# A change to a kernel

A Trainium2 kernel in raw Bass. Each change is traced through the code before it is run; then its result is given, and at the end why.

## The inputs

From the reference program:

~~~python
kernel_name = 'mk_prb_d1_jaxref_r4_49d362'
~~~

The reference program's inputs, by name, type and shape:

~~~text
L0_attn_x: float32 [4, 512, 512]
L0_attn_Win: float32 [2048, 512]
L0_attn_Wconv: float32 [1024, 1, 4]
L0_attn_bconv: float32 [1024]
L0_attn_Wx: float32 [160, 1024]
L0_attn_Wdt: float32 [1024, 128]
L0_attn_bdt: float32 [1024]
L0_attn_Wout: float32 [512, 1024]
L0_attn_A_log: float32 [1024, 16]
L0_attn_D: float32 [1024]
L0_ffn_w_gating: float32 [2, 512, 2048]
L0_ffn_w_linear: float32 [2048, 512]
~~~

## The kernel

This version passes the check below. Parts that the changes do not touch are left out, as marked.

~~~python
from contextlib import ExitStack
# ... lines 2 to 7 stand in the diff
ALU = mybir.AluOpType
ACT = mybir.ActivationFunctionType
P = 128
B, L, H = 4, 512, 512
DI, N, TAPS, R = 1024, 16, 4, 128
HID = 2048
T = B * L
HT = H // P
LT = L // P
KU = DI // P
EPS = 1e-5
FP8_MAX = 240.0
Z_CAP = 30.0
C_TAP, C_BCONV, C_BDT, C_D, NCOL = 0, 4, 5, 6, 7
CHUNK = 2048
CHUNKS = (2 * H // P * HID + HID // P * H) // CHUNK
# ... lines 24 to 30 stand in the diff
FFN_UNITS, MOST = len(HIDS), max(HIDS)
GATE = {4: 8, 5: 0, 6: 8, 7: 4}
OUT_A = {4: 12, 5: 10, 6: 0, 7: 0}
OUT_A_ADDED = {(5, 6): 0, (6, 5): 1, (6, 9): 2, (7, 9): 3}
LIN = {4: (), 5: ((0, 6),), 6: ((1, 4), (2, 12)), 7: ((3, 8),)}
# ... lines 36 to 38 left out
def build(nc, x, xT, win_hs, win_gate, wdt, wx, cols, alog, wffn, wout, outT):
    dram = [nc.dram_tensor(name, shape, dt, kind="Internal").ap() for name, shape, dt in (
        ("xnT_d", [B, P, HT * L], F32), ("xn8_d", [B, P, HT * L], U8), ("unit_d", [B * KU, P, 3 * L], F32),
        ("bc_d", [B, 2 * N, L], F32), ("w8_d", [CHUNKS, P, CHUNK], U8))]
# ... lines 43 to 51 stand in the diff
            return ctx.enter_context(nc.sbuf_tensor(name, shape, dt))
        def ps(name, shape):
# ... lines 54 to 79 stand in the diff
        bc_ps = ps("bc_ps", [P, L])
        z_bank = [ps("z_ps", [P, L]), dt_ps, bc_ps]
        ident_zero, ident_ready = sem("ident_zero"), sem("ident_ready")
        const_loaded, alog_loaded, neg_a_ready = sem("const_loaded"), sem("alog_loaded"), sem("neg_a_ready")
        x_loaded, x_rest_loaded = sem("x_loaded"), sem("x_rest_loaded")
# ... lines 85 to 158 stand in the diff
            links = [0]
            def link(ins, base=0):
                links[0] += 1
                ins.then_inc(dve_done, 1)
# ... lines 163 to 169 stand in the diff
                link(ins)
                var, dev, r, step = (a[:, first:last] for a in (vare, sd, rstd, newton))
                nc.vector.tensor_scalar(var, moments[:, first:last, 1], EPS, None, ALU.add).then_inc(var_ready, 1)
                dve.wait_ge(sd_ready, n)
                link(nc.vector.reciprocal(r, dev))
                link(nc.vector.tensor_tensor(step, r, r, ALU.mult))
# ... lines 176 to 200 stand in the diff
                    for back in range(1, TAPS):
                        ins = nc.vector.scalar_tensor_tensor(
                            out=conv[:, k % 2, back:L], in0=proj[k % 3][:, 0:L - back],
                            scalar=cols_sb[:, k, C_TAP + TAPS - 1 - back:C_TAP + TAPS - back],
                            in1=conv[:, k % 2, back:L], op0=ALU.mult, op1=ALU.add)
# ... lines 206 to 221 stand in the diff
                    if k >= 3:
                        dve.wait_ge(dt_ready, b * KU + k - 2 + KU)
                    nc.vector.tensor_scalar(soft[:, k % 3, :], z_bank[k % 3][:, :], cols_sb[:, k, C_BDT:C_BDT + 1], Z_CAP,
                                            ALU.add, ALU.min).then_inc(z_ready, 1)
                capped(0)
# ... lines 227 to 238 stand in the diff
                for h in range(first, last):
# ... lines 240 to 260 stand in the diff
                        act.wait_ge(hs_ready, b * KU + k - 1)
                    nc.scalar.activation(conv[:, k % 2, :], proj[k % 3][:, :], ACT.Identity,
                                         bias=cols_sb[:, k, C_BCONV:C_BCONV + 1],
                                         scale=cols_sb[:, k, C_TAP + TAPS - 1:C_TAP + TAPS]).then_inc(tap_ready, 1)
                def silu(k):
                    act.wait_ge(conv_ready, b * KU + k + 1)
                    act.wait_ge(du_ready, b * KU + k + 1)
# ... lines 268 to 273 stand in the diff
                    nc.scalar.activation(hsd[:, k % 2, :], hs[:, k, :], ACT.Copy,
                                         scale=cols_sb[:, k, C_D:C_D + 1]).then_inc(hsd_ready, 1)
# ... lines 276 to 299 stand in the diff
                for h in range(first, last):
# ... lines 301 to 349 stand in the diff
        for c in range(4):
            pieces[1 + after + c].append((name, h, c))
    if k < FFN_UNITS:
        for i in range(2 * HIDS[k]):
# ... lines 354 to 360 left out
        for h, after in LIN[k]:
# ... lines 362 to 364 left out
def bank_plan():
# ... lines 366 to 369 left out
                order.append((k, "back", 0))
            order += [(k, name, h) for name, h, c in pieces if c == 0]
    plan = {}
    for n, group in enumerate(order):
# ... lines 374 to 380 stand in the diff
        def sb(name, shape, dt=F32):
            return ctx.enter_context(nc.sbuf_tensor(name, shape, dt))
        def ps(name, shape):
# ... lines 384 to 391 stand in the diff
        xn8 = sb("xn8_b", [P, HT, L], U8)
        wout_sb = sb("wout_sb", [P, KU, H])
        wlin = sb("wlin", [P, HID // P, H], U8)
        wffn = sb("wffn", [P, 2, MOST, HT, 2, P], U8)
        y2 = sb("y2", [P, KU, L])
        sg = sb("sg", [P, 2, L])
        dbu = sb("dbu", [P, SLOTS, L])
        early = sb("early", [P, EARLY, L])
        prod = sb("prod", [P, PRODS, L])
        gate_bf = sb("gate_bf", [P, MOST, L], BF16)
        up_bf = sb("up_bf", [P, MOST, L], BF16)
        act8 = sb("act8", [P, HID // P, L], U8)
        ffn_bf = sb("ffn_bf", [P, L], BF16)
        acc = sb("acc", [P, HT, L])
        y_t = sb("y_t", [P, L])
        da = [ps(f"da{i}", [P, L]) for i in range(SLOTS)]
# ... lines 408 to 414 stand in the diff
        wffn_loaded = [sem(f"wffn_loaded{i}") for i in range(2)]
        xnT_loaded, xn8_loaded = sem("xnT_loaded"), sem("xn8_loaded")
        acc_loaded = [sem(f"acc_loaded{h}") for h in range(HT)]
        out_stored = [sem(f"out_stored{h}") for h in range(HT)]
        da_ready, dbu_ready, scanned = sem("da_ready"), sem("dbu_ready"), sem("scanned")
        prod_ready, prod_used = sem("prod_ready"), sem("prod_used")
        y_t_ready, back_mm, y2_ready = sem("y_t_ready"), sem("back_mm"), sem("y2_ready")
        gate_mm, sg_ready = sem("gate_mm"), sem("sg_ready")
        ffn_mm, ffn_copied, gelu_ready = sem("ffn_mm"), sem("ffn_copied"), sem("gelu_ready")
        act_bf_ready, act8_ready = sem("act_bf_ready"), sem("act8_ready")
        lin_mm, lin_copied, lin_added = sem("lin_mm"), sem("lin_copied"), sem("lin_added")
        out_a_mm, out_a_added = sem("out_a_mm"), sem("out_a_added")
        out_b_mm, out_b_added = sem("out_b_mm"), sem("out_b_added")
        waited = sem("waited_b")
        block = ctx.enter_context(nc.Block())
# ... lines 430 to 433 left out
        def bank_read(b, k, name, at):
            if name == "ffn":
                return ffn_copied, ffn_groups(b, k) + at + 1
# ... lines 437 to 442 left out
            return {"lin": lin_copied, "out_a": out_a_added}[name], b * HT + at + 1
        def unit_loads(b, k):
            return b * (16 * KU // 2) + 16 * (k // 2) + 16
        def run_units(eng, body):
            for k in range(HT):
                body(0, k, True)
            with eng.Fori(0, B - 1) as b:
                for k in range(HT, KU):
                    body(b, k, False)
                for k in range(HT):
                    body(b + 1, k, False)
            for k in range(HT, KU):
                body(B - 1, k, False)
        def row(tensor, n):
            return tensor[bass.ds(n, 1), :, :].rearrange("o p n -> p (o n)")
        @block.sync
        def _(sp):
            def wait(semaphore, value):
                sp.wait_ge(semaphore, value)
                sp.sem_inc(waited, 1)
            def load_unit(u, slot):
                sp.dma_start(unit[:, slot, :, :].rearrange("p w l -> p (w l)"), row(unit_d, u)).then_inc(unit_loaded[slot], 16)
            def load_wgate(k):
# ... lines 466 to 472 stand in the diff
                    tile = sum(HIDS[:k]) + j
                    sp.dma_start(wffn[:, k % 2, j, :, :, :].rearrange("p h s c -> p (h s c)"),
                                 w8_d[tile // 2, :, tile % 2 * (CHUNK // 2):(tile % 2 + 1) * (CHUNK // 2)]).then_inc(wffn_loaded[k % 2], 16)
            def load_xnT(b):
                sp.dma_start(xnT[:, :, :].rearrange("p k l -> p (k l)"), row(xnT_d, b)).then_inc(xnT_loaded, 16)
            def load_xn8(b):
                sp.dma_start(xn8[:, :, :].rearrange("p k l -> p (k l)"), row(xn8_d, b)).then_inc(xn8_loaded, 16)
            def load_acc(b, h):
                sp.dma_start(acc[:, h, :], xT[h * P:(h + 1) * P, bass.ds(b * L, L)]).then_inc(acc_loaded[h], 16)
            def store_out(b, h):
# ... lines 483 to 494 stand in the diff
                    load_xnT(0)
            load_unit(1, 1)
            load_wgate(1)
            load_wffn(1)
            sp.dma_start(wlin[:, :, :].rearrange("p (c k) h -> p c (k h)", c=4),
                         w8_d[HID // P // 2:CHUNKS, :, :].rearrange("c p n -> p c n")).then_inc(const_loaded, 16)
            sp.dma_start(wout_sb[:, :, :], wout).then_inc(const_loaded, 16)
            for h in range(HT):
                load_acc(0, h)
            def loads(b, k, opening):
                u = b * KU + k
                last_batch = isinstance(b, int) and not opening
                if not (opening and k == 0) and not (last_batch and k == KU - 1):
                    wait(da_ready, u * N)
                    wait(dbu_ready, u * N)
                    wait(prod_used, u * N - N + 1 + PRODS)
                    load_unit(u + 1, (k + 1) % 2)
                    wait(gate_mm, u)
                    load_wgate((k + 1) % KU)
                if k < FFN_UNITS - 1 and not (opening and k == 0):
                    wait(ffn_mm, ffn_groups(b, k))
# ... lines 516 to 550 left out
        def _(act):
# ... lines 552 to 554 left out
            def body(b, k, opening):
# ... lines 556 to 558 left out
                for n in range(N):
                    if n == EARLY and not first:
                        act.wait_ge(gate_mm, u)
                        nc.scalar.activation(sg[:, before % 2, :], mm[plan[(before, "gate", 0)][0]][:, :], ACT.Silu).then_inc(sg_ready, 1)
                        if before < FFN_UNITS:
                            act.wait_ge(ffn_copied, ffn_groups(b, k))
                            tiles = gate_bf[:, 0:HIDS[before], :]
# ... lines 566 to 576 left out
                    if k < FFN_UNITS and 0 <= n - 6 < 2 * HIDS[k]:
# ... lines 578 to 581 left out
                        nc.scalar.activation((gate_bf, up_bf)[s][:, j, :], mm[plan[(k, "ffn", n - 6)][0]][:, :],
                                             ACT.Copy).then_inc(ffn_copied, 1)
                    if (k, n) in LIN_COPIED:
# ... lines 585 to 587 left out
                        nc.scalar.activation(ffn_bf[:, :], mm[plan[(LIN_MADE[h], "lin", h)][0]][:, :], ACT.Copy).then_inc(lin_copied, 1)
            nc.scalar.preload_act_table_set("natural_log_exp_and_others")
            run_units(act, body)
            act.wait_ge(gate_mm, B * KU)
            nc.scalar.activation(sg[:, (KU - 1) % 2, :], mm[plan[(KU - 1, "gate", 0)][0]][:, :], ACT.Silu).then_inc(sg_ready, 1)
            sum_of(B * KU - 1)
        @block.gpsimd
        def _(pool):
# ... lines 596 to 599 left out
            def body(b, k, opening):
                u = b * KU + k
                for n in range(N):
                    if n == 0:
                        pool.wait_ge(unit_loaded[k % 2], unit_loads(b, k))
                    if k == 0 and n % NS == 0:
# ... lines 606 to 612 stand in the diff
                        add_lin(b - 1, HT - 1)
            pool.sem_inc(lin_added, 1)
            run_units(pool, body)
            add_lin(B - 1, HT - 1)
        @block.vector
        def _(dve):
            def times_c(b, k, n):
                u = b * KU + k
                dve.wait_ge(scanned, u * N + n + 1)
# ... lines 622 to 628 stand in the diff
                nc.vector.tensor_tensor(y2[:, k, :], bank[:, :], sg[:, k % 2, :], ALU.mult).then_inc(y2_ready, 1)
            def add_first_half(b, h):
                dve.wait_ge(acc_loaded[h], b * 16 + 16)
                dve.wait_ge(out_a_mm, b * HT + h + 1)
                nc.vector.tensor_tensor(acc[:, h, :], mm[plan[(HT + h, "out_a", h)][0]][:, :], acc[:, h, :],
                                        ALU.add).then_inc(out_a_added, 1)
            def add_second_half(b, h, bank):
                dve.wait_ge(out_b_mm, b * HT + h + 1)
                dve.wait_ge(lin_added, b * HT + h + 2)
                nc.vector.tensor_tensor(acc[:, h, :], bank[:, :], acc[:, h, :], ALU.add).then_inc(out_b_added, 1)
            def body(b, k, opening):
                u = b * KU + k
                first = opening and k == 0
                for n in range(N):
                    dve.wait_ge(da_ready, u * N + n + 1)
                    dve.wait_ge(dbu_ready, u * N + n + 1)
                    if n < EARLY and not (first and n < SLOTS):
                        dve.wait_ge(prod_ready, u * N - SLOTS + n + 1)
                    nc.vector.tensor_tensor_scan(da[n % SLOTS][:, :], da[n % SLOTS][:, :] if n >= EARLY else early[:, n, :], dbu[:, n % SLOTS, :], 0.0,
                                                 ALU.mult, ALU.add).then_inc(scanned, 1)
                    if n > 0:
                        times_c(b, k, n - 1)
                    elif k > 0:
                        times_c(b, k - 1, N - 1)
                    elif not opening:
                        times_c(b - 1, KU - 1, N - 1)
                    if n == 3 and 1 <= k < HT and not opening:
                        add_second_half(b - 1, k - 1, mm[plan[(k - 1, "out_b", k - 1)][0]])
                    if n == 4 and 1 <= k <= FFN_UNITS:
                        tiles = gate_bf[:, 0:HIDS[k - 1], :]
                        dve.wait_ge(gelu_ready, b * FFN_UNITS + k)
                        nc.vector.tensor_tensor(tiles, tiles, up_bf[:, 0:HIDS[k - 1], :], ALU.mult).then_inc(act_bf_ready, 1)
                    if n == 5 and 1 <= k <= FFN_UNITS:
                        dve.wait_ge(act_bf_ready, b * FFN_UNITS + k)
                        dve.sem_inc(waited, 1)
                        nc.vector.tensor_scalar(act8[:, sum(HIDS[:k - 1]):sum(HIDS[:k]), :].bitcast(FP8), gate_bf[:, 0:HIDS[k - 1], :],
                                                FP8_MAX, -FP8_MAX, ALU.min, ALU.max, saturate=False).then_inc(act8_ready, 1)
                    if n == 6 and not first:
                        gated(u - 1, (k - 1) % KU, mm[plan[(k, "back", 0)][0]])
                    if (k, n) in OUT_A_ADDED:
                        add_first_half(b, OUT_A_ADDED[k, n])
                    if n == N - 1 and k == HT - 1 and not opening:
                        add_second_half(b - 1, k, mm[plan[(k, "out_b", k)][0]])
# ... lines 672 to 677 left out
        def _(pe):
            def back(u, bank):
                pe.wait_ge(y_t_ready, u + 1)
                for t in range(LT):
                    ins = nc.tensor.transpose(bank[:, t * P:(t + 1) * P], y_t[:, t * P:(t + 1) * P], ident[:, :])
# ... lines 683 to 686 left out
            def take_bank(b, k, group, opening):
                bank, befores = plan[(k,) + group]
# ... lines 689 to 695 left out
            def beside(b, k, piece, opening):
# ... lines 697 to 699 left out
                if name == "ffn":
# ... lines 701 to 705 left out
                    bank = take_bank(b, k, (name, h), opening)
                    pe.sem_inc(waited, 1)
                    for f in range(HT):
                        ins = nc.tensor.matmul(bank[:, :], wffn[:, k % 2, j, f, s, :].bitcast(FP8), xn8[:, f, :].bitcast(FP8),
# ... lines 710 to 714 left out
                bank = group_bank[name]
                if name == "gate":
# ... lines 717 to 720 left out
                    ins = nc.tensor.matmul(bank[:, :], wgate[:, k % 2, c * P:(c + 1) * P], xnT[:, c, :],
                                           start=(c == 0), stop=(c == 3))
                    done = gate_mm
                elif name == "lin":
# ... lines 725 to 728 left out
                    for i in range(4 * c, 4 * c + 4):
                        ins = nc.tensor.matmul(bank[:, :], wlin[:, i, h * P:(h + 1) * P].bitcast(FP8), act8[:, i, :].bitcast(FP8),
                                               start=(i == 0), stop=(i == HID // P - 1))
                    done = lin_mm
                elif name == "out_a":
# ... lines 734 to 736 left out
                    ins = project_out(bank, h, c, 0)
                    done = out_a_mm
                else:
                    if c == 0:
                        pe.wait_ge(y2_ready, b * KU)
                    ins = project_out(bank, h, KU // 2 + c, KU // 2)
# ... lines 743 to 745 left out
            def body(b, k, opening):
                u = b * KU + k
                first = opening and k == 0
                before, *after = pe_pieces(k)
                for piece in before:
                    beside(b, k, piece, opening)
                pe.wait_ge(unit_loaded[k % 2], unit_loads(b, k))
                if not first:
                    pe.wait_ge(y_t_ready, u)
                for t in range(LT):
                    nc.tensor.matmul(yT[:, t * P:(t + 1) * P], unit[:, k % 2, 2, t * P:(t + 1) * P], ident[:, :],
                                     start=(t == 0), stop=False, is_transpose=True, skip_group_check=True)
                if not first:
                    back(u - 1, take_bank(b, k, ("back", 0), opening))
                for n, pieces in enumerate(after):
                    pe.wait_ge(prod_ready, u * N + n + 1)
                    for t in range(LT):
                        ins = nc.tensor.matmul(yT[:, t * P:(t + 1) * P], prod[:, n % PRODS, t * P:(t + 1) * P], ident[:, :],
                                               start=False, stop=(n == N - 1), is_transpose=True, skip_group_check=True)
                    ins.then_inc(prod_used, 1)
                    for piece in pieces:
                        beside(b, k, piece, opening)
# ... lines 768 to 775 left out
            for h in range(HT):
# ... lines 777 to 780 left out
                for c in range(KU // 2, KU):
                    ins = project_out(mm[(h + 1) % 3], h, c, KU // 2)
                ins.then_inc(out_b_mm, 1)
def kernel(L0_attn_x, L0_attn_Win, L0_attn_Wconv, L0_attn_bconv, L0_attn_Wx, L0_attn_Wdt, L0_attn_bdt,
# ... lines 785 to 790 left out
    win_hs = win[0].transpose(3, 0, 2, 1).reshape(P, KU, HT * P)
    win_gate = win[1].transpose(0, 3, 2, 1).reshape(KU, P, HT * P)
    wdt = np.asarray(L0_attn_Wdt).T
    wx = np.asarray(L0_attn_Wx).reshape(R + 2 * N, KU, P).transpose(2, 1, 0)
    columns = [np.asarray(L0_attn_Wconv).reshape(DI, TAPS)]
    columns += [np.asarray(a).reshape(DI, 1) for a in (L0_attn_bconv, L0_attn_bdt, L0_attn_D)]
    cols = np.concatenate(columns, 1).reshape(KU, P, NCOL).transpose(1, 0, 2)
    alog = np.asarray(L0_attn_A_log).reshape(KU, P, N).transpose(1, 0, 2)
# ... lines 799 to 802 left out
    wout = np.asarray(L0_attn_Wout).reshape(H, KU, P).transpose(2, 1, 0)
# ... lines 804 to 810 left out
    outT = nc.dram_tensor("out", (H, T), F32, kind="ExternalOutput").ap()
# ... lines 812 to 814 left out
~~~

## The check

Each version is built for the chip and then run in the instruction-level simulator with its race detector on. The run must end, and the outputs must be finite and agree with the reference within bounds. A version can fail by a data race, a semaphore race, a deadlock, NaN or inf, wrong values, a read of memory that it has not written, or a refusal by the build. The simulator fills memory that was never written with NaN and refuses most reads of bytes that still belong to an earlier tile.

## Change 1, to the kernel above

~~~diff
--- before.py
+++ after.py
@@ -2,6 +2,7 @@
 import concourse.bass as bass
 from concourse import mybir
 F32 = mybir.dt.float32
+F32R = mybir.dt.float32r
 BF16 = mybir.dt.bfloat16
 FP8 = mybir.dt.float8e4
 U8 = mybir.dt.uint8
@@ -24,7 +25,9 @@
 CHUNKS_PER_B = CHUNKS // B
 NS = 2
 G = N // NS
+G_AHEAD = 6
 SLOTS = 4
+DTS = 4
 EARLY = 5
 PRODS = 8
 HIDS = (3, 3, 3, 3, 4)
@@ -43,9 +46,11 @@
     with ExitStack() as both:
         ident = both.enter_context(nc.sbuf_tensor("ident", [P, P], F32))
         neg_a = both.enter_context(nc.sbuf_tensor("neg_a", [P, KU, N], F32))
-        block_a(nc, x, win_hs, wx, wdt, cols, alog, wffn, ident, neg_a, dram)
-        block_b(nc, xT, win_gate, wout, outT, ident, neg_a, dram)
-def block_a(nc, x, win_hs, wx, wdt, cols, alog, wffn, ident, neg_a, dram):
+        b_all = [both.enter_context(nc.sbuf_tensor(f"b_all{g}", [P, NS, L], F32)) for g in range(G_AHEAD)]
+        b_loaded = [both.enter_context(nc.semaphore(f"b_loaded{g}")) for g in range(G)]
+        block_a(nc, x, win_hs, wx, wdt, cols, alog, wffn, ident, neg_a, b_all, b_loaded, dram)
+        block_b(nc, xT, win_gate, wout, outT, ident, neg_a, b_all, b_loaded, dram)
+def block_a(nc, x, win_hs, wx, wdt, cols, alog, wffn, ident, neg_a, b_all, b_loaded, dram):
     xnT_d, xn8_d, unit_d, bc_d, w8_d = dram
     with ExitStack() as ctx:
         def sb(name, shape, dt=F32):
@@ -54,26 +59,34 @@
             return ctx.enter_context(nc.psum_tensor(name, shape, F32))
         def sem(name):
             return ctx.enter_context(nc.semaphore(name))
-        x_all = sb("x_all", [P, B * LT, H])
+        x_rest = sb("x_rest", [P, (B - 1) * LT, H])
         stats = sb("stats", [P, B * LT, 6])
         moments = sb("moments", [P, B * LT, 2])
         vare, sd, rstd, newton = (sb(n, [P, B * LT]) for n in ("vare", "sd", "rstd", "newton"))
         xn = sb("xn", [P, LT, H])
         xnT = sb("xnT", [P, HT, L])
-        xn8 = sb("xn8", [P, HT * L], U8)
+        xnT_hi = sb("xnT_hi", [P, HT, L], F32R)
+        xnT_lo = sb("xnT_lo", [P, HT, L], F32R)
+        xn8 = sb("xn8", [P, HT, L], U8)
         cols_sb = sb("cols_sb", [P, KU, NCOL])
-        win_sb = sb("win_sb", [P, KU, HT * P])
+        win_sb = sb("win_sb", [P, 2, HT * P])
+        win_hi = sb("win_hi", [P, KU, HT * P], F32R)
+        win_lo = sb("win_lo", [P, KU, HT * P], F32R)
         wx_sb = sb("wx_sb", [P, KU, R + 2 * N])
+        wx_hi = sb("wx_hi", [P, KU, R + 2 * N], F32R)
+        wx_lo = sb("wx_lo", [P, KU, R + 2 * N], F32R)
         wdt_sb = sb("wdt_sb", [P, DI])
         conv = sb("conv", [P, 2, L])
         hs = sb("hs", [P, KU, L])
+        hs_hi = sb("hs_hi", [P, 2, L], F32R)
+        hs_lo = sb("hs_lo", [P, 2, L], F32R)
         hsd = sb("hsd", [P, 2, L])
         dtin = sb("dtin", [P, L])
         bc = sb("bc", [2 * N, L])
         soft = sb("soft", [P, 3, L])
-        dt_du = sb("dt_du", [P, 2, 2, L])
-        wf = sb("wf", [P, CHUNKS_PER_B, CHUNK])
-        w8 = sb("w8", [P, CHUNKS_PER_B, CHUNK], U8)
+        dt_du = sb("dt_du", [P, DTS, 2, L])
+        wf = sb("wf", [P, CHUNK])
+        w8 = sb("w8", [P, CHUNK], U8)
         tp = [ps(f"tp{i}", [P, L]) for i in range(2)]
         proj = [ps(f"proj{i}", [P, L]) for i in range(3)]
         dt_ps = ps("dt_ps", [P, L])
@@ -85,74 +98,108 @@
         var_ready, sd_ready = sem("var_ready"), sem("sd_ready")
         xn_ready, xn_used = sem("xn_ready"), sem("xn_used")
         tp_ready, xnT_ready, xnT_stored = sem("tp_ready"), sem("xnT_ready"), sem("xnT_stored")
-        xn8_ready, xn8_stored = sem("xn8_ready"), sem("xn8_stored")
-        wf_loaded = [sem(f"wf_loaded{i}") for i in range(CHUNKS_PER_B)]
-        w8_ready = sem("w8_ready")
-        w8_stored = [sem(f"w8_stored{i}") for i in range(CHUNKS_PER_B)]
+        xn8_stored = sem("xn8_stored")
+        wf_loaded, w8_ready, w8_stored = sem("wf_loaded"), sem("w8_ready"), sem("w8_stored")
+        win_loaded, win_split = [sem(f"win_loaded{i}") for i in range(2)], sem("win_split")
+        win_hi_ready, wx_hi_ready, wx_split = sem("win_hi_ready"), sem("wx_hi_ready"), sem("wx_split")
+        hi_ready, lo_ready = sem("hi_ready"), sem("lo_ready")
+        hs_hi_ready, hs_lo_ready, ssm_summed = sem("hs_hi_ready"), sem("hs_lo_ready"), sem("ssm_summed")
         proj_ready, tap_ready, conv_ready, hs_ready = sem("proj_ready"), sem("tap_ready"), sem("conv_ready"), sem("hs_ready")
         hsd_ready, hsd_stored = sem("hsd_ready"), [sem(f"hsd_stored{i}") for i in range(2)]
-        ssm_ready, ssm_copied, bc_stored = sem("ssm_ready"), sem("ssm_copied"), sem("bc_stored")
+        ssm_copied, bc_stored = sem("ssm_copied"), sem("bc_stored")
         dt_mm, z_ready, exp_done, soft_ready = sem("dt_mm"), sem("z_ready"), sem("exp_done"), sem("soft_ready")
         dt_ready, du_ready = sem("dt_ready"), sem("du_ready")
-        dt_du_stored = [sem(f"dt_du_stored{i}") for i in range(2)]
+        dt_du_stored = [sem(f"dt_du_stored{i}") for i in range(DTS)]
         dve_done = sem("dve_done")
         waited = sem("waited")
         block = ctx.enter_context(nc.Block())
         def row(tensor, n):
             return tensor[bass.ds(n, 1), :, :].rearrange("o p n -> p (o n)")
+        def run_batches(eng, body):
+            with eng.Fori(0, B - 1) as b:
+                body(b, False)
+            body(B - 1, True)
         @block.sync
         def _(sp):
             def wait(semaphore, value):
                 sp.wait_ge(semaphore, value)
                 sp.sem_inc(waited, 1)
-            for b in range(B):
-                sp.dma_start(x_all[:, b * LT:(b + 1) * LT, :], x[b * L:(b + 1) * L, :].rearrange("(t p) h -> p t h", p=P)
+            def load_x(b):
+                tiles = x_rest[:, (b - 1) * LT:b * LT, :] if b else xn[:, :, :]
+                sp.dma_start(tiles, x[b * L:(b + 1) * L, :].rearrange("(t p) h -> p t h", p=P)
                              ).then_inc(x_rest_loaded if b else x_loaded, 16)
-                if b == 0:
-                    sp.dma_start(win_sb[:, :, :], win_hs).then_inc(const_loaded, 16)
+            def load_chunk(c):
+                sp.dma_start(wf[:, :], row(wffn, c)).then_inc(wf_loaded, 16)
+            load_x(0)
+            for k in range(KU):
+                if k == 2:
                     sp.dma_start(cols_sb[:, :, :], cols).then_inc(const_loaded, 16)
                     sp.dma_start(wx_sb[:, :, :], wx).then_inc(const_loaded, 16)
                     sp.dma_start(wdt_sb[:, :], wdt).then_inc(const_loaded, 16)
-            sp.dma_start(neg_a[:, :, :], alog).then_inc(alog_loaded, 16)
-            with sp.Fori(0, B) as b:
-                for i in range(CHUNKS_PER_B):
-                    wait(w8_ready, b * CHUNKS_PER_B + i + 1)
-                    sp.dma_start(wf[:, i, :], row(wffn, b * CHUNKS_PER_B + i)).then_inc(wf_loaded[i], 16)
+                    sp.dma_start(neg_a[:, :, :], alog).then_inc(alog_loaded, 16)
+                if k >= 2:
+                    sp.wait_ge(win_split, k - 1)
+                sp.dma_start(win_sb[:, k % 2, :], win_hs[:, k, :]).then_inc(win_loaded[k % 2], 16)
+            for b in range(1, B):
+                load_x(b)
+            load_chunk(0)
+            def body(b, last):
+                def chunk(i):
+                    c = b * CHUNKS_PER_B + i
+                    wait(w8_ready, c + 1)
+                    sp.dma_start(row(w8_d, c), w8[:, :]).then_inc(w8_stored, 16)
+                    if not (last and i == CHUNKS_PER_B - 1):
+                        load_chunk(c + 1)
                 wait(xnT_ready, b * HT + HT + 2)
                 sp.dma_start(row(xnT_d, b), xnT[:, :, :].rearrange("p k l -> p (k l)")).then_inc(xnT_stored, 16)
-                wait(xn8_ready, b + 2)
-                sp.dma_start(row(xn8_d, b), xn8[:, :]).then_inc(xn8_stored, 16)
-                for i in range(CHUNKS_PER_B):
-                    wait(w8_ready, b * CHUNKS_PER_B + i + 1 + CHUNKS_PER_B)
-                    sp.dma_start(row(w8_d, b * CHUNKS_PER_B + i), w8[:, i, :]).then_inc(w8_stored[i], 16)
+                sp.dma_start(row(xn8_d, b), xn8[:, :, :].rearrange("p k l -> p (k l)")).then_inc(xn8_stored, 16)
+                if last:
+                    sp.wait_ge(bc_stored, 32)
+                    for g in range(len(b_all)):
+                        sp.dma_start(b_all[g][:, :, :].rearrange("p n l -> p (n l)"),
+                                     bc_d[0:1, g * NS:(g + 1) * NS, :].rearrange("o n l -> o (n l)").broadcast_to([P, NS * L])
+                                     ).then_inc(b_loaded[g], 16)
                 for k in range(KU):
                     wait(hsd_ready, b * KU + k + 2)
                     sp.dma_start(row(unit_d, b * KU + k)[:, 2 * L:3 * L], hsd[:, k % 2, :]).then_inc(hsd_stored[k % 2], 16)
+                    if k in (1, 4):
+                        chunk(k // 3)
                 wait(ssm_copied, b + 1)
                 sp.dma_start(row(bc_d, b), bc[:, :]).then_inc(bc_stored, 16)
+                chunk(2)
                 for k in range(KU):
                     wait(du_ready, b * KU + k + 1 + KU)
-                    sp.dma_start(row(unit_d, b * KU + k)[:, 0:2 * L], dt_du[:, k % 2, :, :].rearrange("p w l -> p (w l)")
-                                 ).then_inc(dt_du_stored[k % 2], 16)
-            for stored in [xnT_stored, xn8_stored, bc_stored] + w8_stored:
+                    sp.dma_start(row(unit_d, b * KU + k)[:, 0:2 * L], dt_du[:, k % DTS, :, :].rearrange("p w l -> p (w l)")
+                                 ).then_inc(dt_du_stored[k % DTS], 16)
+            run_batches(sp, body)
+            for stored in (xnT_stored, xn8_stored, bc_stored):
                 wait(stored, 16 * B + 16)
-            for stored in hsd_stored + dt_du_stored:
+            wait(w8_stored, 16 * CHUNKS + 16)
+            for stored in hsd_stored:
                 wait(stored, 16 * B * (KU // 2) + 16)
+            for stored in dt_du_stored:
+                wait(stored, 16 * B * (KU // DTS) + 16)
         @block.gpsimd
         def _(pool):
             nc.gpsimd.memset(ident[:, :], 0.0).then_inc(ident_zero, 1)
             pool.wait_ge(ident_zero, 1)
             nc.gpsimd.affine_select(out=ident[:, :], in_=ident[:, :], compare_op=ALU.not_equal, fill=1.0,
                                     base=0, pattern=[[-1, P]], channel_multiplier=1).then_inc(ident_ready, 1)
-            with pool.Fori(0, B) as b:
-                pool.wait_ge(xnT_ready, b * HT + HT + 2)
-                pool.wait_ge(xn8_stored, b * 16 + 16)
-                pool.sem_inc(waited, 1)
-                nc.gpsimd.tensor_copy(xn8[:, :].bitcast(FP8), xnT[:, :, :].rearrange("p k l -> p (k l)"),
-                                      saturate=False).then_inc(xn8_ready, 1)
+            for k in range(KU):
+                pool.wait_ge(win_hi_ready, k + 1)
+                nc.gpsimd.tensor_tensor(win_lo[:, k, :], win_sb[:, k % 2, :], win_hi[:, k, :], ALU.subtract).then_inc(win_split, 1)
+                if k == 2:
+                    pool.wait_ge(wx_hi_ready, 1)
+                    nc.gpsimd.tensor_tensor(wx_lo[:, :, :], wx_sb[:, :, :], wx_hi[:, :, :], ALU.subtract).then_inc(wx_split, 1)
+            def body(b, last):
+                for k in range(KU):
+                    pool.wait_ge(hs_hi_ready, b * KU + k + 1)
+                    pool.wait_ge(ssm_summed, b * KU + k + 1)
+                    nc.gpsimd.tensor_tensor(hs_lo[:, k % 2, :], hs[:, k, :], hs_hi[:, k % 2, :], ALU.subtract).then_inc(hs_lo_ready, 1)
                 for k in range(KU):
                     pool.wait_ge(dt_ready, b * KU + k + 1 + KU)
-                    nc.gpsimd.tensor_tensor(dt_du[:, k % 2, 1, :], dt_du[:, k % 2, 0, :], hs[:, k, :], ALU.mult).then_inc(du_ready, 1)
+                    nc.gpsimd.tensor_tensor(dt_du[:, k % DTS, 1, :], dt_du[:, k % DTS, 0, :], hs[:, k, :], ALU.mult).then_inc(du_ready, 1)
+            run_batches(pool, body)
         @block.vector
         def _(dve):
             STATS_LINKS, CONV_LINKS = 6, 2
@@ -163,7 +210,7 @@
                 dve.wait_ge(dve_done, base + links[0])
             def layernorm(first, last, n):
                 for t in range(first, last):
-                    ins = nc.vector.bn_stats(out=stats[:, t, :], in_=x_all[:, t, :])
+                    ins = nc.vector.bn_stats(out=stats[:, t, :], in_=xn[:, t, :] if t < LT else x_rest[:, t - LT, :])
                 link(ins)
                 for t in range(first, last):
                     ins = nc.vector.bn_aggr(out=moments[:, t, :], in_=stats[:, t, :])
@@ -176,25 +223,28 @@
                 link(nc.vector.tensor_tensor(step, step, var, ALU.mult))
                 link(nc.vector.tensor_scalar(step, step, -0.5, 1.5, ALU.mult, ALU.add))
                 link(nc.vector.tensor_tensor(r, r, step, ALU.mult))
-            def normalise(b):
+            def normalise(b, x_tile):
                 for t in range(LT):
-                    tile = bass.ds(b * LT + t, 1)
-                    ins = nc.vector.tensor_scalar(xn[:, t, :], x_all[:, tile, :].rearrange("p o h -> p (o h)"),
-                                                  moments[:, tile, 0:1].rearrange("p o c -> p (o c)"), rstd[:, tile],
-                                                  ALU.subtract, ALU.mult)
+                    at = bass.ds(b * LT + t, 1)
+                    ins = nc.vector.tensor_scalar(xn[:, t, :], x_tile(t), moments[:, at, 0:1].rearrange("p o c -> p (o c)"),
+                                                  rstd[:, at], ALU.subtract, ALU.mult)
                 ins.then_inc(xn_ready, 1)
-            dve.sem_inc(w8_ready, CHUNKS_PER_B)
+            def low_tiles(b):
+                for h in range(HT):
+                    dve.wait_ge(hi_ready, b * HT + h + 1)
+                    nc.vector.tensor_tensor(xnT_lo[:, h, :], tp[h % 2][:, :], xnT_hi[:, h, :], ALU.subtract).then_inc(lo_ready, 1)
             dve.sem_inc(dt_ready, KU)
             dve.wait_ge(x_loaded, 16)
             layernorm(0, LT, 1)
-            normalise(0)
+            normalise(0, lambda t: xn[:, t, :])
+            low_tiles(0)
             dve.wait_ge(x_rest_loaded, 16 * (B - 1))
             layernorm(LT, B * LT, 2)
             dve.wait_ge(neg_a_ready, 1)
             nc.vector.tensor_scalar(neg_a[:, :, :], neg_a[:, :, :], -1.0, None, ALU.mult).then_inc(neg_a_ready, 1)
-            dve.wait_ge(const_loaded, 64)
+            dve.wait_ge(const_loaded, 48)
             before = links[0]
-            with dve.Fori(0, B) as b:
+            def body(b, last):
                 links[0] = before
                 for k in range(KU):
                     dve.wait_ge(tap_ready, b * KU + k + 1)
@@ -206,16 +256,18 @@
                         if back < TAPS - 1:
                             link(ins, b * (KU * CONV_LINKS))
                     ins.then_inc(conv_ready, 1)
-                    if k == 1:
+                    if k == 0 and not last:
                         dve.wait_ge(xn_used, b + 1)
-                        normalise((b + 1) % B)
-                    if 2 <= k < 2 + CHUNKS_PER_B:
-                        i = k - 2
-                        dve.wait_ge(wf_loaded[i], b * 16 + 16)
-                        dve.wait_ge(w8_stored[i], b * 16 + 16)
+                        normalise(b + 1, lambda t: x_rest[:, bass.ds(b * LT + t, 1), :].rearrange("p o h -> p (o h)"))
+                    if k in (1, 4, 7):
+                        c = b * CHUNKS_PER_B + k // 3
+                        dve.wait_ge(wf_loaded, c * 16 + 16)
+                        dve.wait_ge(w8_stored, c * 16 + 16)
                         dve.sem_inc(waited, 1)
-                        nc.vector.tensor_scalar(w8[:, i, :].bitcast(FP8), wf[:, i, :], FP8_MAX, -FP8_MAX,
+                        nc.vector.tensor_scalar(w8[:, :].bitcast(FP8), wf[:, :], FP8_MAX, -FP8_MAX,
                                                 ALU.min, ALU.max, saturate=False).then_inc(w8_ready, 1)
+                if not last:
+                    low_tiles(b + 1)
                 assert links[0] == before + KU * CONV_LINKS
                 def capped(k):
                     dve.wait_ge(dt_mm, b * KU + k + 1)
@@ -227,12 +279,13 @@
                 capped(1)
                 for k in range(KU):
                     dve.wait_ge(soft_ready, b * KU + k + 1)
-                    dve.wait_ge(dt_du_stored[k % 2], b * (16 * KU // 2) + 16 * (k // 2) + 16)
+                    dve.wait_ge(dt_du_stored[k % DTS], b * (16 * KU // DTS) + 16 * (k // DTS) + 16)
                     nc.vector.scalar_tensor_tensor(
-                        out=dt_du[:, k % 2, 0, :], in0=z_bank[k % 3][:, :], scalar=cols_sb[:, k, C_BDT:C_BDT + 1],
+                        out=dt_du[:, k % DTS, 0, :], in0=z_bank[k % 3][:, :], scalar=cols_sb[:, k, C_BDT:C_BDT + 1],
                         in1=soft[:, k % 3, :], op0=ALU.add, op1=ALU.max).then_inc(dt_ready, 1)
                     if k + 2 < KU:
                         capped(k + 2)
+            run_batches(dve, body)
         @block.scalar
         def _(act):
             def copy_tiles(b, first, last):
@@ -240,21 +293,33 @@
                     act.wait_ge(tp_ready, b * HT + h + 1)
                     if h == 0:
                         act.wait_ge(xnT_stored, b * 16 + 16)
-                        act.wait_ge(xn8_ready, b + 1)
+                        act.wait_ge(xn8_stored, b * 16 + 16)
+                    nc.scalar.activation(xnT_hi[:, h, :], tp[h % 2][:, :], ACT.Copy).then_inc(hi_ready, 1)
+                    nc.scalar.activation(xn8[:, h, :].bitcast(FP8), tp[h % 2][:, :], ACT.Copy, saturate=False)
                     nc.scalar.activation(xnT[:, h, :], tp[h % 2][:, :], ACT.Copy).then_inc(xnT_ready, 1)
             act.sem_inc(xnT_ready, 2)
-            act.sem_inc(xn8_ready, 1)
+            act.sem_inc(lo_ready, 2)
+            act.sem_inc(ssm_summed, 2)
             act.sem_inc(du_ready, KU)
             act.sem_inc(hsd_ready, 1)
             act.wait_ge(var_ready, 1)
             nc.scalar.activation(sd[:, 0:LT], vare[:, 0:LT], ACT.Sqrt).then_inc(sd_ready, 1)
+            def split_win(k):
+                act.wait_ge(win_loaded[k % 2], 16 * (k // 2) + 16)
+                nc.scalar.activation(win_hi[:, k, :], win_sb[:, k % 2, :], ACT.Copy).then_inc(win_hi_ready, 1)
+            split_win(0)
+            split_win(1)
             copy_tiles(0, 0, HT)
+            for k in range(2, KU):
+                split_win(k)
+                if k == 2:
+                    act.wait_ge(const_loaded, 48)
+                    nc.scalar.activation(wx_hi[:, :, :], wx_sb[:, :, :], ACT.Copy).then_inc(wx_hi_ready, 1)
             act.wait_ge(var_ready, 2)
             nc.scalar.activation(sd[:, LT:], vare[:, LT:], ACT.Sqrt).then_inc(sd_ready, 1)
             act.wait_ge(alog_loaded, 16)
             nc.scalar.activation(neg_a[:, :, :], neg_a[:, :, :], ACT.Exp).then_inc(neg_a_ready, 1)
-            act.wait_ge(const_loaded, 64)
-            with act.Fori(0, B) as b:
+            def body(b, last):
                 def newest_tap(k):
                     act.wait_ge(proj_ready, b * KU + k + 1)
                     if k >= 2:
@@ -268,6 +333,10 @@
                     if k == 0:
                         act.wait_ge(hsd_ready, b * KU + 1)
                     nc.scalar.activation(hs[:, k, :], conv[:, k % 2, :], ACT.Silu).then_inc(hs_ready, 1)
+                def high_part(k):
+                    act.wait_ge(hs_ready, b * KU + k + 1)
+                    act.wait_ge(ssm_summed, b * KU + k + 1)
+                    nc.scalar.activation(hs_hi[:, k % 2, :], hs[:, k, :], ACT.Copy).then_inc(hs_hi_ready, 1)
                 def skip_term(k):
                     act.wait_ge(hs_ready, b * KU + k + 1)
                     act.wait_ge(hsd_stored[k % 2], b * (16 * KU // 2) + 16 * (k // 2) + 16)
@@ -276,24 +345,27 @@
                 newest_tap(0)
                 for k in range(1, KU):
                     newest_tap(k)
+                    silu(k - 1)
                     if k >= 2:
                         skip_term(k - 2)
-                    silu(k - 1)
-                copy_tiles(b + 1, 0, 2)
+                    high_part(k - 1)
+                silu(KU - 1)
                 skip_term(KU - 2)
-                silu(KU - 1)
-                copy_tiles(b + 1, 2, HT)
+                high_part(KU - 1)
+                if not last:
+                    copy_tiles(b + 1, 0, HT)
                 skip_term(KU - 1)
-                act.wait_ge(ssm_ready, b + 1)
+                nc.scalar.preload_act_table_set("natural_log_exp_and_others")
+                act.wait_ge(ssm_summed, b * KU + KU + 2)
                 act.wait_ge(bc_stored, b * 16 + 16)
                 nc.scalar.activation(dtin[:, :], dt_ps[:, :], ACT.Copy)
                 nc.scalar.activation(bc[:, :], bc_ps[0:2 * N, :], ACT.Copy).then_inc(ssm_copied, 1)
-                nc.scalar.preload_act_table_set("natural_log_exp_and_others")
                 for k in range(KU):
                     act.wait_ge(z_ready, b * KU + k + 1)
                     nc.scalar.activation(soft[:, k % 3, :], soft[:, k % 3, :], ACT.Exp).then_inc(exp_done, 1)
                     act.wait_ge(exp_done, b * KU + k + 1)
                     nc.scalar.activation(soft[:, k % 3, :], soft[:, k % 3, :], ACT.Ln, bias=1.0).then_inc(soft_ready, 1)
+            run_batches(act, body)
         @block.tensor
         def _(pe):
             def transposes(b, first, last):
@@ -301,49 +373,65 @@
                     if h == 0:
                         pe.wait_ge(xn_ready, b + 1)
                     pe.wait_ge(xnT_ready, b * HT + h + 1)
+                    pe.wait_ge(lo_ready, b * HT + h + 1)
                     for t in range(LT):
                         ins = nc.tensor.transpose(tp[h % 2][:, t * P:(t + 1) * P], xn[:, t, h * P:(h + 1) * P], ident[:, :])
                     ins.then_inc(tp_ready, 1)
-            for stored in [xnT_stored, xn8_stored, bc_stored] + w8_stored + hsd_stored + dt_du_stored:
+            def products(bank, hi, lo, high, low, start, stop):
+                nc.tensor.matmul(bank, hi, low, start=start, stop=False)
+                nc.tensor.matmul(bank, lo, high, start=False, stop=False)
+                return nc.tensor.matmul(bank, hi, high, start=False, stop=stop)
+            def project(b, k):
+                if k >= 3:
+                    pe.wait_ge(conv_ready, b * KU + k - 2)
+                if k == 0:
+                    pe.wait_ge(xnT_ready, b * HT + HT + 2)
+                    pe.wait_ge(lo_ready, b * HT + HT + 2)
+                pe.wait_ge(win_split, k + 1)
+                for h in range(HT):
+                    part = slice(h * P, (h + 1) * P)
+                    ins = products(proj[k % 3][:, :], win_hi[:, k, part], win_lo[:, k, part], xnT_hi[:, h, :], xnT_lo[:, h, :],
+                                   h == 0, h == HT - 1)
+                    if k == 0 and h == 0:
+                        ins.then_inc(xn_used, 1)
+                ins.then_inc(proj_ready, 1)
+            for stored in [xnT_stored, xn8_stored, bc_stored, w8_stored] + hsd_stored + dt_du_stored:
                 pe.sem_inc(stored, 16)
             pe.wait_ge(ident_ready, 1)
             transposes(0, 0, HT)
-            pe.wait_ge(const_loaded, 64)
-            with pe.Fori(0, B) as b:
-                def project(k):
-                    if k >= 3:
-                        pe.wait_ge(conv_ready, b * KU + k - 2)
-                    for h in range(HT):
-                        ins = nc.tensor.matmul(proj[k % 3][:, :], win_sb[:, k, h * P:(h + 1) * P], xnT[:, h, :],
-                                               start=(h == 0), stop=(h == HT - 1))
-                        if k == 0 and h == 0:
-                            ins.then_inc(xn_used, 1)
-                    ins.then_inc(proj_ready, 1)
+            project(0, 0)
+            project(0, 1)
+            pe.wait_ge(const_loaded, 48)
+            pe.wait_ge(wx_split, 1)
+            def body(b, last):
                 def ssm_inputs(k):
-                    pe.wait_ge(hs_ready, b * KU + k + 1)
+                    pe.wait_ge(hs_lo_ready, b * KU + k + 1)
                     if k == 0:
                         pe.wait_ge(dt_ready, b * KU + KU)
-                    nc.tensor.matmul(dt_ps[:, :], wx_sb[:, k, 0:R], hs[:, k, :], start=(k == 0), stop=(k == KU - 1))
-                    ins = nc.tensor.matmul(bc_ps[0:2 * N, :], wx_sb[:, k, R:R + 2 * N], hs[:, k, :],
-                                           start=(k == 0), stop=(k == KU - 1))
-                    if k == KU - 1:
-                        ins.then_inc(ssm_ready, 1)
-                pe.wait_ge(xnT_ready, b * HT + HT + 2)
-                project(0)
-                project(1)
-                for k in range(2, KU):
-                    project(k)
-                    ssm_inputs(k - 2)
-                transposes(b + 1, 0, 2)
-                ssm_inputs(KU - 2)
-                transposes(b + 1, 2, HT)
-                ssm_inputs(KU - 1)
-                pe.wait_ge(ssm_copied, b + 1)
-                for k in range(KU):
+                    high, low = hs_hi[:, k % 2, :], hs_lo[:, k % 2, :]
+                    products(dt_ps[:, :], wx_hi[:, k, 0:R], wx_lo[:, k, 0:R], high, low, k == 0, k == KU - 1)
+                    products(bc_ps[0:2 * N, :], wx_hi[:, k, R:], wx_lo[:, k, R:], high, low, k == 0, k == KU - 1
+                             ).then_inc(ssm_summed, 1)
+                def project_dt(k):
                     if k >= 3:
                         pe.wait_ge(dt_ready, b * KU + k - 2 + KU)
                     nc.tensor.matmul(z_bank[k % 3][:, :], wdt_sb[:, k * P:(k + 1) * P], dtin[:, :],
                                      start=True, stop=True).then_inc(dt_mm, 1)
+                for k in range(2, KU):
+                    project(b, k)
+                    if k >= 3:
+                        ssm_inputs(k - 3)
+                ssm_inputs(KU - 3)
+                if not last:
+                    transposes(b + 1, 0, HT)
+                ssm_inputs(KU - 2)
+                ssm_inputs(KU - 1)
+                pe.wait_ge(ssm_copied, b + 1)
+                for k in range(KU):
+                    project_dt(k)
+                    if k in (2, 5) and not last:
+                        project(b + 1, k // 3)
+            run_batches(pe, body)
 def pe_pieces(k):
     pieces = [[] for _ in range(1 + N)]
     def group(after, name, h=0):
@@ -374,7 +462,7 @@
         twice = [(g, True, i) for i, g in enumerate(order)] + [(g, False, i) for i, g in enumerate(order[:n])]
         plan[group] = (n % 3, [(g, wrapped) for g, wrapped, i in reversed(twice) if i % 3 == n % 3][:3])
     return plan
-def block_b(nc, xT, win_gate, wout, outT, ident, neg_a, dram):
+def block_b(nc, xT, win_gate, wout, outT, ident, neg_a, b_all, b_loaded, dram):
     xnT_d, xn8_d, unit_d, bc_d, w8_d = dram
     plan = bank_plan()
     with ExitStack() as ctx:
@@ -384,8 +472,8 @@
             return ctx.enter_context(nc.psum_tensor(name, shape, F32))
         def sem(name):
             return ctx.enter_context(nc.semaphore(name))
-        b_all = sb("b_all", [P, N, L])
-        c_all = sb("c_all", [P, N, L])
+        b_all = b_all + [sb(f"b_all{g}", [P, NS, L]) for g in range(G_AHEAD, G)]
+        c_all = [sb(f"c_all{g}", [P, NS, L]) for g in range(G)]
         unit = sb("unit", [P, 2, 3, L])
         wgate = sb("wgate", [P, 2, HT * P])
         xnT = sb("xnT_b", [P, HT, L])
@@ -408,7 +496,6 @@
         yT = ps("yT", [P, L])
         mm = [ps(f"mm{i}", [P, L]) for i in range(3)]
         const_loaded = sem("const_loaded_b")
-        b_loaded = [sem(f"b_loaded{g}") for g in range(G)]
         c_loaded = [sem(f"c_loaded{g}") for g in range(G)]
         unit_loaded = [sem(f"unit_loaded{i}") for i in range(2)]
         wgate_loaded = [sem(f"wgate_loaded{i}") for i in range(2)]
@@ -466,7 +553,7 @@
                 sp.dma_start(wgate[:, k % 2, :], win_gate[k]).then_inc(wgate_loaded[k % 2], 16)
             def load_states(b, g, all_, first, loaded):
                 src = bc_d[bass.ds(b, 1), first + g * NS:first + (g + 1) * NS, :].rearrange("o n l -> o (n l)")
-                sp.dma_start(all_[:, g * NS:(g + 1) * NS, :].rearrange("p n l -> p (n l)"),
+                sp.dma_start(all_[g][:, :, :].rearrange("p n l -> p (n l)"),
                              src.broadcast_to([P, NS * L])).then_inc(loaded[g], 16)
             def load_wffn(k):
                 for j in range(HIDS[k]):
@@ -483,12 +570,12 @@
                 wait(out_b_added, b * HT + h + 1 + HT)
                 sp.dma_start(outT[h * P:(h + 1) * P, bass.ds(b * L, L)], acc[:, h, :]).then_inc(out_stored[h], 16)
             load_unit(0, 0)
-            load_states(0, 0, b_all, 0, b_loaded)
             load_states(0, 0, c_all, N, c_loaded)
             load_xn8(0)
             load_wffn(0)
             for g in range(1, G):
-                load_states(0, g, b_all, 0, b_loaded)
+                if g >= G_AHEAD:
+                    load_states(0, g, b_all, 0, b_loaded)
                 load_states(0, g, c_all, N, c_loaded)
                 if g == 4:
                     load_wgate(0)
@@ -606,7 +693,7 @@
                         pool.wait_ge(b_loaded[n // NS], b * 16 + 16)
                     if not (opening and k == 0 and n < SLOTS):
                         pool.wait_ge(scanned, u * N + n - SLOTS + 1)
-                    nc.gpsimd.tensor_tensor(dbu[:, n % SLOTS, :], unit[:, k % 2, 1, :], b_all[:, n, :], ALU.mult).then_inc(dbu_ready, 1)
+                    nc.gpsimd.tensor_tensor(dbu[:, n % SLOTS, :], unit[:, k % 2, 1, :], b_all[n // NS][:, n % NS, :], ALU.mult).then_inc(dbu_ready, 1)
                     if (k, n) in LIN_ADDED:
                         add_lin(b, LIN_ADDED[k, n])
                     if n == 9 and k == 0 and not opening:
@@ -622,7 +709,7 @@
                 dve.wait_ge(prod_used, u * N + n + 1)
                 if k == 0 and n % NS == 0:
                     dve.wait_ge(c_loaded[n // NS], b * 16 + 16)
-                nc.vector.tensor_tensor(prod[:, n % PRODS, :], da[n % SLOTS][:, :], c_all[:, n, :], ALU.mult).then_inc(prod_ready, 1)
+                nc.vector.tensor_tensor(prod[:, n % PRODS, :], da[n % SLOTS][:, :], c_all[n // NS][:, n % NS, :], ALU.mult).then_inc(prod_ready, 1)
             def gated(u, k, bank):
                 dve.wait_ge(back_mm, u + 1)
                 dve.wait_ge(sg_ready, u + 1)
~~~

### Trace

1. Hunks in order.
- Constants: `F32R`, `G_AHEAD = 6`, `DTS = 4`.
- `build`: six `b_all{g}` and all `b_loaded` now span both blocks.
- `block_a` buffers: `x_rest`, hi/lo pairs in F32R (`xnT`, `win`, `wx`, `hs`), two-slot `win_sb`, four-slot `dt_du`, single `wf` and `w8`.
- Semaphores and SP: streamed `win_sb`, one chunk at a time, `b_all` prefetch, last batch peeled.
- Pool: `win_lo`, `wx_lo`, `hs_lo`.
- DVE: batch 0 normalised in place in `xn`, `low_tiles`, casts at k = 1, 4, 7.
- ACT: `copy_tiles` writes `xnT_hi`, `xn8`, `xnT`; `split_win`, `high_part`.
- PE: three-term `products`, `project(b + 1, ...)` moved into the dt loop.
- `block_b`: `b_all` and `c_all` become lists.

2. Space. KiB per partition in `block_a`: `b_all` 24, `ident` and `neg_a` 1, `x_rest` 24, `xn`, `xnT`, `xnT_hi`, `xnT_lo` 32, `xn8` 2, `win_sb` 4, `win_hi` and `win_lo` 32, three `wx` 15, `wdt_sb` 4, `conv` 4, `hs` 16, `hs_hi` and `hs_lo` 8, `hsd` 4, `dtin` and `bc` 4, `soft` 6, `dt_du` 16, `wf` 8, `w8` 2, small tensors about 1. The total is about 207, against the roughly 208 KiB usable that the Trainium skill (SBUF — State Buffer) gives. In bytes: the round items sum to 205 KiB = 209,920, `ident` and `neg_a` make 210,944, `stats` 384, `moments` 128, four vectors 256 and `cols_sb` 224 make 211,936. The limit is about 212,800, so about 900 bytes remain. It fits. `block_b` keeps the same 64 KiB of B and C. No PSUM tensor is added.

3. Counts. `CHUNKS` = (8·2048 + 16·512)/2048 = 12, so `CHUNKS_PER_B` = 3, matching `chunk(0)`, `chunk(1)` (k = 1, 4) and `chunk(2)`. `const_loaded` now has three DMAs: 48. Final waits: `w8_stored` 16 + 192 = 208 = `16 * CHUNKS + 16`; each `dt_du_stored` 16 + 16·4·2 = 144, as written.

4. PSUM readers of `tp`. ACT reads `tp[h % 2]` three times in `copy_tiles`:
`activation(xnT_hi[:, h, :], tp[h % 2][:, :], ACT.Copy).then_inc(hi_ready, 1)`,
then `activation(xn8[:, h, :].bitcast(FP8), tp[h % 2][:, :], ...)`,
then `activation(xnT[:, h, :], tp[h % 2][:, :], ...).then_inc(xnT_ready, 1)`.
DVE in `low_tiles` does `dve.wait_ge(hi_ready, b * HT + h + 1)` and then `tensor_tensor(xnT_lo[:, h, :], tp[h % 2][:, :], xnT_hi[:, h, :], ALU.subtract)`.
Is the DVE read of `tp` ordered against ACT's second and third reads? For b = 0, h = 0: `tp_ready` reaches 1, ACT's first copy ends and `hi_ready` becomes 1. DVE has finished `normalise(0, ...)` and sits at this wait, so it starts reading `tp[0]`. ACT's next two instructions read `tp[0]` with no wait before them. `low_tiles` has no wait on `xnT_ready`, and ACT waits on `lo_ready` nowhere in `copy_tiles`. `tp[0]` is `[128, 512]` fp32, 2 KiB per partition, one whole bank in all four quadrants. The Trainium skill (PSUM — Partial Sum Buffer) states that two engines on one bank and quadrant at once raise `PSUM_COLLISION`, a ScalarE read against a VectorE read included. Nothing orders these reads, and the pair recurs for every h and every batch (b = 3, h = 3: `hi_ready` 16, `tp[1]`). This is a bank conflict in the prologue.

5. PE rewriting `tp`. `transposes` for h = 2 waits `xnT_ready >= 3` and `lo_ready >= 3`. Both start at 2, so 3 means that ACT's last read and DVE's read of `tp[0]` for h = 0 are complete. For b = 3, h = 3 the value 16 means 14 tiles done, which includes h = 1 on the same bank. The write side is guarded.

6. `xn8` store. SP waits `xnT_ready >= b * HT + HT + 2` and then stores `xn8`. The `xn8` copy carries no increment; the increment sits on the next ACT instruction. The Trainium skill (PSUM — Partial Sum Buffer) states that the ScalarE queue is strict FIFO, which is not a stated completion order. The order rests on the following `xnT` copy alone: a possible weakness, met later than step 4. The overwrite is held by `act.wait_ge(xn8_stored, b * 16 + 16)`.

7. `win_sb` ring. Load k waits `win_split >= k - 1`; for k = 2 that is Pool's subtract for k = 0, which followed `win_hi_ready >= 1`, so both readers of slot 0 are done. `split_win(7)` waits `win_loaded[1] >= 64`, the fourth load. One DMA is in flight per semaphore. PE reads after `win_split >= k + 1`. Closed by those waits.

8. `wf` and `w8`. Cast c waits `wf_loaded >= 16c + 16` and `w8_stored >= 16c + 16` (seed 16 plus c stores). SP waits `w8_ready >= c + 1`, stores `w8` and loads chunk c + 1. For c = 11 no load follows. Is there a cycle? `chunk(1)` comes after `hsd_ready` for k = 4, and DVE needs chunk 2 only after conv k = 7; cast 1 at k = 4 needs `chunk(0)`, issued after `hsd` k = 1, which needs only conv 1 and 2. No cycle forms.

9. `hs_hi` and `hs_lo`. `ssm_summed` starts at 2; `high_part(k)` and Pool wait `b * KU + k + 1`, so `ssm_inputs(k - 2)` is done with the slot. PE runs `ssm_inputs(k - 3)` after `project(b, k)`; ACT's `high_part(2)` needs `ssm_inputs(0)`, issued after `project(b, 3)`, which needs `conv_ready` 1. At the tail, `transposes(b + 1)` for h = 2 needs `copy_tiles`, which follows `high_part(7)`, which needs `ssm_inputs(5)`; that is issued before the transposes. `low_tiles(b + 1)` follows conv 7 on DVE. Progress holds.

10. Early `project(b + 1, 0)` and `(b + 1, 1)`. They write `proj[0]` and `proj[1]`, last read by conv 6 and 7. PE has passed `hs_lo_ready` for k = 7, which follows `silu(7)` and `conv_ready`. `normalise(b + 1)` waits `xn_used >= b + 1`, raised by a matmul after `transposes(b)`. Both are ordered through semaphores.

11. `dt_du` slots. k = 5, b = 1 waits `dt_du_stored[1] >= 32 + 16 + 16 = 64`: seed plus three stores, the last from k = 1. Correct. The `b_all` prefetch waits `bc_stored >= 32`, by which batch 0 is stored, and gives `b_loaded[g]` 16 for g < 6, as Pool expects.

12. F32R operands. `xnT_hi`, `win_hi`, `wx_hi`, `hs_hi` are written by ACT under those names, the lo parts by DVE or Pool, all in SBUF and before the matmuls. The Trainium skill does not say whether GpSimd may read or write float32r, so a refusal cannot be shown from the printed lines.

13. Weighing. The unordered ACT and DVE reads of `tp[h % 2]` in step 4 exist on every schedule and come first, at b = 0, h = 0. The `xn8` store of step 6 is only possible and comes later. A build refusal over float32r is unshown. The version is expected to fail by a PSUM bank conflict, unless the detector ignores read pairs.

Verdict before the run: it fails with a data race (chance of passing: 27 in 100).

### Result

The version failed with a data race.

~~~text
PsumBankConflict: PSUM bank conflict (core 0): DVE READ(tp0) and the earlier Activation READ(tp0) both use PSUM bank 0, partitions 0-31, and nothing orders them: the earlier instruction is Activation instruction #6 and engine DVE is only synchronized with Activation instructions through #4.
Prior Instruction I-1020 : ACT Activation out=[dt.float32@xnT_set:[[2048, 128], [1, 512]]] in=[dt.float32@tp0_set:[[512, 128], [1, 512]], 0, 1, 0] func=ActivationFunctionType.Copy  update:S[xnT_ready]++1
Current Instruction I-553 : DVE TensorTensor wait:S[hi_ready]>=1 out=[dt.float32r@xnT_lo_set:[[2048, 128], [1, 512]]] in=[dt.float32@tp0_set:[[512, 128], [1, 512]], dt.float32r@xnT_hi_set:[[2048, 128], [1, 512]]] op=AluOpType.subtract  update:S[lo_ready]++1
~~~

## Trying a fix

Step 4 found this fault. Activation #6, I-1020, is the `xnT` copy that raises `xnT_ready`; DVE I-553 waits only `hi_ready` >= 1, hence through #4. With seed 2, `low_tiles` must also wait `xnT_ready` >= `b * HT + h + 3`.

~~~diff
--- before.py
+++ after.py
@@ -233,4 +233,5 @@
                 for h in range(HT):
                     dve.wait_ge(hi_ready, b * HT + h + 1)
+                    dve.wait_ge(xnT_ready, b * HT + h + 3)
                     nc.vector.tensor_tensor(xnT_lo[:, h, :], tp[h % 2][:, :], xnT_hi[:, h, :], ALU.subtract).then_inc(lo_ready, 1)
             dve.sem_inc(dt_ready, KU)
~~~

The new value counts the seed of 2 and the tile's last ACT read, so DVE reads `tp[h % 2]` alone, and `lo_ready` still holds PE off. ACT's copy of tile h waits for no subtract of that tile, so no cycle forms. No space is added. The remaining risk is a later fault hidden by the early stop, such as a float32r operand or the `xn8` store, which makes passing likely but not certain. Chance of passing: 77 in 100.

The patched version passed the check.

The run confirms that one added wait orders the bank; the patched version was not run on a chip. It cures the fault and gives up only the colliding overlap of DVE's subtract with ACT's later reads of a tile. The kept `hi_ready` wait adds nothing for the detector, which takes a wait on a later ACT instruction to cover the earlier ones. "must also wait" is too strong: placing the `xnT_hi` copy, with its increment, last of the three would also order the reads.

## Why change 1 failed

The rule comes from the Trainium skill (PSUM — Partial Sum Buffer): two engines on one bank and quadrant at once collide, read against read included. A chip would be harmed too: status 1004 and wrong data for the colliding readers (not run). Before the change, one ACT copy was the only printed reader of `tp`, so no second engine's read had to be ordered against it.

The trace in hindsight. Step 4 decided it and holds: it found the unordered reads at their first occurrence. The failing run settles the doubt in step 13, since the detector counts read pairs. The passing run shows that the build accepted the space total of step 2 and the float32r operands on GpSimd of step 12. The `xn8` copy of step 6, without its own increment, stands in the patched version too, and for the detector the wait on the later `xnT` copy covers it; that pass settles nothing about the chip.

To carry over. When a change gives a PSUM tile a reader on a second engine, check that waits order its read, one way or the other, against each access of the other engine to the same bank and quadrant, reads included, and not only against the instruction that produced its other operand.
